# A change to a kernel

A Trainium2 kernel in raw Bass. Each change is traced through the code before it is run; then its result is given, and at the end why.

## The inputs

From the reference program:

~~~python
kernel_name = 'mk_adaln_d2_jaxref_r8_9d8ab7'
~~~

The reference program's inputs, by name, type and shape:

~~~text
L0_attn_x: float32 [8, 512, 128]
L0_attn_ln1_w: float32 [128]
L0_attn_ln1_b: float32 [128]
L0_attn_ln2_w: float32 [128]
L0_attn_ln2_b: float32 [128]
L0_attn_q_w: float32 [128, 128]
L0_attn_q_b: float32 [128]
L0_attn_k_w: float32 [128, 128]
L0_attn_k_b: float32 [128]
L0_attn_v_w: float32 [128, 128]
L0_attn_v_b: float32 [128]
L0_attn_o_w: float32 [128, 128]
L0_attn_o_b: float32 [128]
L0_attn_in_proj_w: float32 [128, 512]
L0_attn_conv_w: float32 [256, 4]
L0_attn_conv_b: float32 [256]
L0_attn_x_proj_w: float32 [256, 40]
L0_attn_dt_w: float32 [8, 256]
L0_attn_dt_b: float32 [256]
L0_attn_A_log: float32 [256, 16]
L0_attn_D_param: float32 [256]
L0_attn_ssm_out_w: float32 [256, 128]
L0_attn_mix_weight: float32 [128]
L0_attn_ffn_w1: float32 [128, 512]
L0_attn_ffn_b1: float32 [512]
L0_attn_ffn_w2: float32 [512, 128]
L0_attn_ffn_b2: float32 [128]
L0_ffn_Wr1: float32 [128, 32]
L0_ffn_br1: float32 [32]
L0_ffn_Wr2: float32 [32, 8]
L0_ffn_br2: float32 [8]
L0_ffn_Ws1: float32 [128, 512]
L0_ffn_bs1: float32 [512]
L0_ffn_Ws2: float32 [512, 128]
L0_ffn_bs2: float32 [128]
L0_ffn_We1: float32 [8, 128, 512]
L0_ffn_be1: float32 [8, 512]
L0_ffn_We2: float32 [8, 512, 128]
L0_ffn_be2: float32 [8, 128]
L0_c: float32 [8, 128]
L0_wmod: float32 [128, 768]
L1_attn_Wq: float32 [128, 128]
L1_attn_bq: float32 [128]
L1_attn_Wk: float32 [128, 128]
L1_attn_bk: float32 [128]
L1_attn_Wv: float32 [128, 128]
L1_attn_bv: float32 [128]
L1_ffn_W_r: float32 [128, 128]
L1_ffn_W_k: float32 [128, 128]
L1_ffn_W_v: float32 [128, 128]
L1_ffn_mu_r: float32 [128]
L1_ffn_mu_k: float32 [128]
L1_c: float32 [8, 128]
L1_wmod: float32 [128, 768]
~~~

## The kernel

This version passes the check below. Parts that the changes do not touch are left out, as marked.

~~~python
from contextlib import ExitStack
import concourse.bass as bass
from concourse import mybir
F32 = mybir.dt.float32
BF16 = mybir.dt.bfloat16
ALU = mybir.AluOpType
ACT = mybir.ActivationFunctionType
AX = mybir.AxisListType
P = 128
NB = 8
T = 512
EPS = 1e-5
QS = 8.0 ** -0.5
NEG = -1e30
SSM_RATE = 24.5
class Op:
    def __init__(self, eng, fn, waits, step):
        self.eng, self.fn, self.waits, self.step = eng, fn, waits, step
        self.signals = False
        self.sem = None
        self.value = 0
class Program:
    def __init__(self):
        self.queues = {e: [] for e in ("pe", "dve", "act", "pool", "sp")}
    def op(self, eng, fn, *waits, sem=None, step=1):
        flat = []
        for w in waits:
            if isinstance(w, (list, tuple)):
                flat += [x for x in w if x is not None]
            elif w is not None:
                flat.append(w)
        for w in flat:
            w.signals = True
        o = Op(eng, fn, flat, step)
        if sem is not None:
            o.sem, o.value = sem, step
        self.queues[eng].append(o)
        return o
    def number(self, sems):
        for eng, q in self.queues.items():
            n = 0
            for o in q:
                if o.sem is None and o.signals:
                    n += 1
                    o.sem, o.value = sems[eng], n
    def emit(self, eng, handle):
        seen = {}
        for o in self.queues[eng]:
            need = {}
            for w in o.waits:
                if w.value > max(seen.get(id(w.sem), 0), need.get(id(w.sem), (0, None))[0]):
                    need[id(w.sem)] = (w.value, w.sem)
            for k, (v, s) in need.items():
                handle.wait_ge(s, v)
                seen[k] = v
            ins = o.fn(handle)
            if o.value:
                ins.then_inc(o.sem, o.step)
def run_together(lead, pieces, *others):
    due = [0.0] * len(others)
    for _ in lead:
        for i, (g, n, _) in enumerate(others):
            due[i] += n / pieces
            while due[i] >= 1:
                due[i] -= 1
                next(g, None)
    for g, _, whole in others:
        if whole:
            for _ in g:
                pass
def build(nc, d, out):
    pr = Program()
    with ExitStack() as ctx:
        def sb(name, shape, dt=F32):
            return ctx.enter_context(nc.sbuf_tensor(name, shape, dt))
        bank = [ctx.enter_context(nc.psum_tensor(f"bank{i}", [P, 512], F32)) for i in range(8)]
        def pe(fn, *w):
            return pr.op("pe", fn, *w)
        def dve(fn, *w):
            return pr.op("dve", fn, *w)
        def act(fn, *w):
            return pr.op("act", fn, *w)
        def pool(fn, *w):
            return pr.op("pool", fn, *w)
        ndma = [0]
        def dma(dst, src, *w, eng="sp"):
            s = ctx.enter_context(nc.semaphore(f"s_dma{ndma[0]}"))
            ndma[0] += 1
            return pr.op(eng, lambda e: e.dma_start(dst, src), *w, sem=s, step=16)
        def mm(o, l, r, *w, start=True, stop=True, pos=None):
            return pe(lambda e: e.matmul(o, l, r, start=start, stop=stop, tile_position=pos, skip_group_check=True), *w)
        def tr(o, i, idn, *w):
            return pe(lambda e: e.transpose(o, i, idn), *w)
        def actv(o, i, f, *w, scale=1.0, bias=0.0):
            return act(lambda e: e.activation(o, i, f, scale=scale, bias=bias), *w)
        def table(name, *w):
            return act(lambda e: e.preload_act_table_set(name), *w)
        def tt(eng, o, a, b, op, *w):
            return pr.op(eng, lambda e: e.tensor_tensor(o, a, b, op), *w)
        def ts(eng, o, a, s1, s2, op0, op1, *w):
            if s2 is None:
                return pr.op(eng, lambda e: e.tensor_scalar(o, a, s1, None, op0), *w)
            return pr.op(eng, lambda e: e.tensor_scalar(o, a, s1, s2, op0, op1), *w)
        def stt(o, a, s, b, op0, op1, *w):
            return dve(lambda e: e.scalar_tensor_tensor(out=o, in0=a, scalar=s, in1=b, op0=op0, op1=op1), *w)
        free = {}
        hT = sb("hT", [P, NB, T])
        nT = sb("nT", [P, NB, T])
        big = sb("big", [P, 2, NB, 2, T])
        xc = big[:, 0]
        zg = big[:, 1]
        ident = sb("ident", [P, P])
        cmat = sb("cmat", [P, P])
        omat = sb("omat", [P, P])
        ones = sb("ones", [1, P])
        mask = sb("mask", [P, 512], BF16)
        seld = sb("seld", [P, P])
        epsc = sb("epsc", [P, 1])
        stg = nT[:, 3, :]
        vrow = stg[:, 384:512]
        vcol = sb("vcol", [P, P])
# ... lines 122 to 124 left out
        qbs = sb("qbs", [P, 1])
        On = sb("On", [P, 2, T])
        win = On[:, 0, :]
        cw = sb("cw", [P, 2, 4])
        wxp = sb("wxp", [P, 2, 40])
        wdt = sb("wdt", [8, 256])
        alog = sb("alog", [P, 2, 16])
        wso = sb("wso", [P, 2, P])
        wr1 = sb("wr1", [P, 32])
        br1 = sb("br1", [32, 1])
        wr2 = sb("wr2", [33, 8])
        bsum = sb("bsum", [33, P])
        crow = stg[0:16, 0:P]
        cT = sb("cT", [P, 16])
        mod = sb("mod", [P, 2, 6, NB])
        gab = sb("gab", [P, 4, NB])
        gtmp = sb("gtmp", [P, 3, 4, NB])
        avec = sb("avec", [P, 4])
        woT = stg[:, 256:384]
        xin = xc.rearrange("p a b c -> p (a b c)")[:, 0:4096].rearrange("p (n c) -> p n c", c=P)
        xd = d["L0_attn_x"].rearrange("b (n p) c -> b p n c", p=P)
        l_x = [dma(xin[:, 4 * b:4 * b + 4, :], xd[b]) for b in range(NB)]
        ROWS = [("ln1_w", "L0_attn_ln1_w", 1), ("ln1_b", "L0_attn_ln1_b", 1), ("ln2_w", "L0_attn_ln2_w", 1),
                ("ln2_b", "L0_attn_ln2_b", 1), ("o_b", "L0_attn_o_b", 1), ("v_b", "L0_attn_v_b", 1),
                ("conv_b", "L0_attn_conv_b", 2), ("dt_b", "L0_attn_dt_b", 2), ("D", "L0_attn_D_param", 2),
                ("mix", "L0_attn_mix_weight", 1), ("ffn_b1", "L0_attn_ffn_b1", 4), ("ffn_b2", "L0_attn_ffn_b2", 1),
                ("bs1", "L0_ffn_bs1", 4), ("be1", "L0_ffn_be1", 32), ("mu_r", "L1_ffn_mu_r", 1),
                ("mu_k", "L1_ffn_mu_k", 1), ("q_b", "L0_attn_q_b", 1), ("k_b", "L0_attn_k_b", 1)]
        v0 = pool(lambda e: e.memset(vrow, 0.0))
        l_rows = [v0]
        at = {}
        n = 0
        for k, name, m in ROWS:
            src = d[name]
            src = src.rearrange("e (m c) -> (e m) c", c=P) if len(src.shape) == 2 else src.rearrange("(m c) -> m c", c=P)
            at[k] = n
            l_rows.append(dma(vrow[n:n + m, :], src, v0, eng="act"))
            n += m
        NR = n
        def col(k, j=0):
            return vcol[:, at[k] + j:at[k] + j + 1]
        l_c = [dma(crow[0:8, :], d["L0_c"]), dma(crow[8:16, :], d["L1_c"])]
        wm = nT[:, 0:3, :].rearrange("p a b -> p (a b)").rearrange("p (l k c) -> p l k c", l=2, k=6)
        l_wm = [dma(wm[:, 0], d["L0_wmod"].rearrange("p (k c) -> p k c", k=6)),
                dma(wm[:, 1], d["L1_wmod"].rearrange("p (k c) -> p k c", k=6))]
# ... lines 170 to 178 left out
        z0 = [pool(lambda e: e.memset(wo[:], 0.0))]
        c_id0 = pool(lambda e: e.memset(ident[:], 0.0))
        c_id = pool(lambda e: e.affine_select(out=ident[:], in_=ident[:], compare_op=ALU.not_equal, fill=1.0, base=0,
                                              pattern=[[-1, P]], channel_multiplier=1), c_id0)
        c_om = pool(lambda e: e.memset(omat[:], 1.0 / P))
        c_cm = tt("pool", cmat[:], ident[:], omat[:], ALU.subtract, c_id, c_om)
        c_on = pool(lambda e: e.memset(ones[:], 1.0))
        c_ep = pool(lambda e: e.memset(epsc[:], EPS))
# ... lines 187 to 195 left out
        for i in range(4):
            l_wo.append(dma(wo[32 * i:32 * i + 8, :, :],
                            d["L0_attn_o_w"].rearrange("(g i d) n -> i d g n", i=4, d=8)[i], z0))
        zb = pool(lambda e: e.memset(bsum[:], 0.0))
        l_rest = {
            "wr1": dma(wr1[:], d["L0_ffn_Wr1"]),
            "br1": dma(br1[:], d["L0_ffn_br1"].rearrange("(p o) -> p o", o=1)),
            "wr2": dma(wr2[0:32, :], d["L0_ffn_Wr2"]),
            "br2": dma(wr2[32:33, :], d["L0_ffn_br2"].rearrange("(o p) -> o p", o=1)),
            "be2": dma(bsum[0:8, :], d["L0_ffn_be2"], zb),
            "bs2": dma(bsum[32:33, :], d["L0_ffn_bs2"].rearrange("(o p) -> o p", o=1), zb),
        }
        t = tr(bank[0][:, 0:NR], vrow[0:NR, :], ident[0:NR, 0:NR], l_rows, c_id)
        c_v = actv(vcol[:, 0:NR], bank[0][:, 0:NR], ACT.Copy, t)
        c_early = [t]
        t = tr(bank[1][:, 0:16], crow, ident[0:16, 0:16], l_c, c_id)
        c_cT = actv(cT[:], bank[1][:, 0:16], ACT.Silu, t)
        last = None
        for l in range(2):
            for k in range(6):
                last = mm(bank[2][:, 48 * l + 8 * k:48 * l + 8 * k + 8], wm[:, l, k, :], cT[:, 8 * l:8 * l + 8], c_cT, l_wm)
        md = actv(mod[:].rearrange("p l k b -> p (l k b)"), bank[2][:, 0:96], ACT.Copy, last)
        free["wm"] = [last, md] + c_early
        sc = [ts("dve", mod[:, :, k, :], mod[:, :, k, :], 1.0, None, ALU.add, None, md) for k in (1, 4)]
        g = mod[:].rearrange("p l (u k) b -> p l u k b", u=2)[:, :, :, 2, :]
# ... lines 221 to 228 left out
        c_mod = [c_g] + sc
        def gate(j, b):
            return gab[:, j, b:b + 1]
        sgm = actv(avec[:, 0:1], col("mix"), ACT.Sigmoid, c_v)
        om1 = ts("dve", avec[:, 1:2], avec[:, 0:1], -1.0, 1.0, ALU.mult, ALU.add, sgm)
        t = t_wo = mm(bank[3][:, 0:2], woT, vcol[:, at["v_b"]:at["v_b"] + 2], l_woT, c_v)
        t = ts("dve", avec[:, 2:3], bank[3][:, 0:1], col("o_b"), None, ALU.add, None, t)
        c_av = [om1, tt("dve", avec[:, 3:4], avec[:, 2:3], avec[:, 0:1], ALU.mult, t, sgm)]
        ea = actv(alog[:], alog[:], ACT.Exp, l_al)
        c_A = ts("dve", alog[:], alog[:], -1.0, None, ALU.mult, None, ea)
        c_qb = ts("dve", qbs[:], col("q_b"), QS, None, ALU.mult, None, c_v)
        r_x = [None] * NB
        for b in range(NB):
            bk = bank[4 + b % 4]
            for j in range(4):
                t = tr(bk[:, P * j:P * j + P], xin[:, 4 * b + j, :], ident[:], l_x[b], c_id, free.get(f"b{4 + b % 4}"))
            if b % 2:
                r_x[b] = actv(hT[:, b, :], bk[:], ACT.Copy, t)
            else:
                r_x[b] = dve(lambda e, b=b, bk=bk: e.tensor_copy(hT[:, b, :], bk[:]), t)
            free[f"b{4 + b % 4}"] = [r_x[b]]
        free["xin"] = r_x
        lsq = sb("lsq", [P, 2, T])
        lrs = sb("lrs", [P, 2, T])
        for i in range(8):
            free.setdefault(f"b{i}", [c_v, c_cT, md, c_av[1]] + r_x)
        ln_n = [0]
        def layer_norm(dst, src, scale, shift, b0, *w, dst_free=None, fold=None):
            i = ln_n[0] % 2
            ln_n[0] += 1
            c = mm(bank[b0][:], cmat[:], src, c_cm, free[f"b{b0}"], *w)
            s = actv(lsq[:, i, :], bank[b0][:], ACT.Square, c, free.get(f"lsq{i}"))
            v = mm(bank[b0 + 1][:], omat[:], lsq[:, i, :], s, c_om, free[f"b{b0 + 1}"])
            free[f"lsq{i}"] = [v]
            g1 = actv(lrs[:, i, :], bank[b0 + 1][:], ACT.Ln, v, c_ep, free.get(f"lrs{i}"), bias=epsc[:])
            free[f"b{b0 + 1}"] = [g1]
            g2 = actv(lrs[:, i, :], lrs[:, i, :], ACT.Exp, g1, scale=-0.5)
            xcen, rstd = bank[b0][:], lrs[:, i, :]
            if fold:
                xcen, rstd = [a.rearrange("p (s j) -> p s j", s=fold) for a in (xcen, rstd)]
            o = stt(dst, xcen, scale, rstd, ALU.mult, ALU.mult, g2, dst_free)
            free[f"b{b0}"] = [o]
            free[f"lrs{i}"] = [o]
            return ts("pool", dst, dst, shift, None, ALU.add, None, o)
        table("natural_log_exp_and_others")
        r_h = [None] * NB
        r_n = [None] * NB
        for b in range(NB):
            r_h[b] = layer_norm(hT[:, b, :], hT[:, b, :], mod[:, 0, 1, b:b + 1], mod[:, 0, 0, b:b + 1], 2 * (b % 4),
                                r_x[b], c_mod, md)
        for b in range(NB):
            r_n[b] = layer_norm(nT[:, b, :], hT[:, b, :], col("ln1_w"), col("ln1_b"), 2 * (b % 4),
                                r_h[b], dst_free=free["wm"] + [t_wo])
        r_xc = [[None, None] for _ in range(NB)]
# ... lines 283 to 303 left out
        def tmp(name, shape, dt=F32):
            return scr.enter_context(nc.sbuf_tensor(name, shape, dt))
        QK = tmp("QK", [P, 2, 3, 4, T], BF16)
# ... lines 307 to 311 left out
        PT = tmp("PT", [P, 3, T])
        Os = tmp("Os", [P, T])
        rdn = lrs
        parts_d = [nc.dram_tensor(f"parts{i}", (2, 3, P, T), BF16, kind="Internal").ap() for i in range(2)]
        s_pw = [ctx.enter_context(nc.semaphore(f"s_pw{i}")) for i in range(2)]
        s_pr = [ctx.enter_context(nc.semaphore(f"s_pr{i}")) for i in range(3)]
        s_mr = [ctx.enter_context(nc.semaphore(f"s_mr{i}")) for i in range(2)]
        count = {}
        def dmas(sem, pairs, *w, eng="sp"):
            count[id(sem)] = count.get(id(sem), 0) + 16 * len(pairs)
            ops = [pr.op(eng, lambda e, a=a, c=c: e.dma_start(a, c), *w, sem=sem, step=16) for a, c in pairs]
            for o in ops:
                o.value = count[id(sem)]
            return ops[-1]
        zi = [pool(lambda e: e.memset(Vb[:], 0.0)), pool(lambda e: e.memset(mrow[:], 1.0))]
        zi.append(pool(lambda e: e.memset(Vb[:].rearrange("p a t h j -> p (a t h) j")[:, :, 8:9], 1.0), zi[0]))
        s_on = ctx.enter_context(nc.semaphore("s_on"))
# ... lines 329 to 331 left out
        def take():
            k = ring[0] % 3
            ring[0] += 1
            return k
# ... lines 336 to 404 left out
        late = []
        later = []
        tick = [0]
        def weigh(b, g, parts, sl, ready):
            k = 3 + g % 2
            for i, kj, off in parts:
                n = T - P * kj
                m = mm(bank[k][32 * i:32 * i + 32, P * kj:T], Vb[:, b % 2, kj, 4 * g + i, :],
                       PT[:, sl, off:off + n], ready, r_v[b], free[f"b{k}"] if kj == 0 else None,
                       start=(kj == 0), stop=(kj == 3), pos=(0, 32 * i))
            free[f"PT{sl}"] = [m]
            return m
# ... lines 417 to 445 left out
        def settle(n):
            while len(late) > n:
                b, g, parts, sl, ready, end = late.pop(0)
                m = weigh(b, g, parts, sl, ready)
                if end:
                    if g == 3:
                        free[f"V{b % 2}"] = [m]
                    later.append(normalise(b, g, m))
            for x in list(later):
                if next(x, 0) == 0:
                    later.remove(x)
# ... lines 457 to 499 left out
        def take2():
            k = 5 + ring2[0] % 3
            ring2[0] += 1
            return k
# ... lines 504 to 567 left out
            def spread(n):
                sl = n % 2
                return tt("pool", dBx[:, sl], dtxT[:], bc[:, :, n:n + 1].broadcast_to([P, 4, 256]), ALU.mult,
                          r_dx, e2, free.get(f"dBx{sl}"))
# ... lines 572 to 620 left out
        def chain(*gens):
            for x in gens:
                yield from x
        def drain(gen):
            for _ in gen:
                pass
        def prepare(u):
            if u % 2 == 0:
                yield from project(u // 2)
            fetch(u)
            yield
        NU = 2 * NB
        ssm = chain(*[state_space(b) for b in range(NB)])
        drain(prepare(0))
        run_together(maxima(0), 33, (prepare(1), 1, True), (ssm, 8, False))
        for u in range(NU):
            others = [(ssm, SSM_RATE, False)]
            if u + 1 < NU:
                others.append((maxima(u + 1), 43, True))
            if u + 2 < NU:
                others.append((prepare(u + 2), 18 if u % 2 == 0 else 20, True))
            run_together(attend(u), 20, *others)
        while late or later:
            settle(0)
        drain(ssm)
        r_sm = [h_last[b][0] for b in range(NB)]
        scr.close()
        xT = sb("xT", [P, NB, T])
        done4 = r_sm + [pr.queues[e][-1] for e in ("pe", "dve", "act", "pool")]
        scr = ExitStack()
        we1 = big[:, 0].rearrange("p b h t -> p (b h t)")[:, 0:4096].rearrange("p (e i) -> p e i", e=8)
        we2 = big[:, 0].rearrange("p b h t -> p (b h t)")[:, 4096:8192].rearrange("p (e k n) -> p e k n", e=8, k=4)
        l_e1 = dma(we1, d["L0_ffn_We1"].rearrange("e c i -> c e i"), done4)
        l_e2 = dma(we2, d["L0_ffn_We2"].rearrange("e (k p) n -> p e k n", p=P), done4)
        hid = tmp("hid", [P, 2, 4, T])
        xin2 = tmp("xin2", [P, 2, 4, P])
        w1 = tmp("w1", [P, 512])
        w2 = tmp("w2", [P, 4, P])
        ws1 = tmp("ws1", [P, 512])
        ws2 = tmp("ws2", [P, 4, P])
        l_rest["w1"] = dma(w1[:], d["L0_attn_ffn_w1"], done4)
        l_rest["w2"] = dma(w2[:], d["L0_attn_ffn_w2"].rearrange("(k p) n -> p k n", p=P), done4)
        l_rest["ws1"] = dma(ws1[:], d["L0_ffn_Ws1"], done4)
        l_rest["ws2"] = dma(ws2[:], d["L0_ffn_Ws2"].rearrange("(k p) n -> p k n", p=P), done4)
        for i in range(8):
            free[f"b{i}"] = free[f"b{i}"] + done4
        r_h2 = [layer_norm(nT[:, b, :], hT[:, b, :], col("ln2_w"), col("ln2_b"), 2 * (b % 4), r_sm[b], done4)
                for b in range(NB)]
        r_x2 = [None] * NB
        pend = []
        def ffn_down(b, gl):
            k = 6 + b % 2
            for c in range(4):
                m = mm(bank[k][:], w2[:, c, :], hid[:, b % 2, c, :], gl[c], l_rest["w2"], free[f"b{k}"], start=(c == 0), stop=(c == 3))
            free[f"hid{b % 2}"] = [m]
            a = stt(hT[:, b, :], bank[k][:], col("ffn_b2"), hT[:, b, :], ALU.add, ALU.add, m, r_h2[b])
            l = dma(xin2[:, b % 2], xd[b], free.get(f"xin2{b % 2}"), done4)
            for j in range(4):
                m = tr(bank[k][:, P * j:P * j + P], xin2[:, b % 2, j, :], ident[:], l, a)
            free[f"xin2{b % 2}"] = [m]
            r_x2[b] = stt(xT[:, b, :], hT[:, b, :], gate(0, b), bank[k][:], ALU.mult, ALU.add, m, a, c_g, done4)
            free[f"b{k}"] = [r_x2[b]]
        u = 0
        for b in range(NB):
            gl = []
            for c in range(4):
                k = u % 6
                u += 1
                m = mm(bank[k][:], w1[:, P * c:P * c + P], nT[:, b, :], r_h2[b], l_rest["w1"], free[f"b{k}"])
                x = actv(hid[:, b % 2, c, :], bank[k][:], ACT.Gelu, m, free.get(f"hid{b % 2}"), done4, bias=col("ffn_b1", c))
                free[f"b{k}"] = [x]
                gl.append(x)
            free[f"nT{b}"] = [m]
            pend.append((b, gl))
            if len(pend) > 1:
                ffn_down(*pend.pop(0))
        ffn_down(*pend.pop(0))
        table("natural_log_exp_and_others")
        r_h3 = [layer_norm(nT[:, b, :], xT[:, b, :], mod[:, 0, 4, b:b + 1], mod[:, 0, 3, b:b + 1], 2 * (b % 3), r_x2[b],
                           dst_free=free[f"nT{b}"]) for b in range(NB)]
        hr = tmp("hr", [33, 2, T])
        lg = tmp("lg", [P, 32, 8])
        pb_ = tmp("pb_", [P, 32, 8])
        oh = tmp("oh", [P, 32, 8])
        pk = tmp("pk", [P, 32, 8])
        wgt = tmp("wgt", [P, 32, 8])
        iot = tmp("iot", [P, 8])
        st = tmp("st", [P, 8, 32])
        iot_i = tmp("iot_i", [P, 8], mybir.dt.int32)
        h1 = dve(lambda e: e.memset(hr[32:33, :, :], 1.0), done4)
        io = pool(lambda e: e.iota(iot_i[:], pattern=[[-1, 8]], base=8, channel_multiplier=0), done4)
        io = pool(lambda e: e.tensor_copy(iot[:], iot_i[:]), io)
        for b in range(NB):
            k = b % 4
            m = mm(bank[k][0:32, :], wr1[:], nT[:, b, :], r_h3[b], l_rest["wr1"], free[f"b{k}"])
            x = ts("dve", hr[0:32, b % 2, :], bank[k][0:32, :], br1[:, 0:1], 0.0, ALU.add, ALU.max, m, l_rest["br1"],
                   free.get(f"hr{b % 2}"), done4)
            free[f"b{k}"] = [x]
            for j in range(4):
                m = mm(bank[5][:, 32 * b + 8 * j:32 * b + 8 * j + 8], hr[:, b % 2, P * j:P * j + P], wr2[:],
                       x, h1, l_rest["wr2"], l_rest["br2"], free["b5"])
            free[f"hr{b % 2}"] = [m]
        lgf = lg[:].rearrange("p t e -> p (t e)")
        x = dve(lambda e: e.tensor_copy(lgf, bank[5][:, 0:256]), m, done4)
        free["b5"] = [x]
        def bcast(a):
            return a.rearrange("p (t o) -> p t o", o=1).broadcast_to([P, 32, 8])
        def red(dst, src, op, *w):
            return dve(lambda e: e.tensor_reduce(dst, src, AX.X, op), *w)
        x = red(st[:, 0, :], lg[:], ALU.max, x)
        x = tt("dve", lg[:], lg[:], bcast(st[:, 0, :]), ALU.subtract, x)
        x = actv(pb_[:], lg[:], ACT.Exp, x)
        x = red(st[:, 1, :], pb_[:], ALU.add, x)
# ... lines 734 to 740 left out
        y1 = tt("dve", oh[:], iob, bcast(st[:, 4, :]), ALU.is_equal, y)
        y = stt(pb_[:].rearrange("p t e -> p (t e)"), oh[:].rearrange("p t e -> p (t e)"), -4.0,
                pb_[:].rearrange("p t e -> p (t e)"), ALU.mult, ALU.add, y1)
        y = red(st[:, 5, :], pb_[:], ALU.max, y)
# ... lines 745 to 747 left out
        z = tt("dve", pk[:], iob, bcast(st[:, 6, :]), ALU.is_equal, z)
        y = tt("dve", st[:, 7, :], st[:, 5, :], st[:, 3, :], ALU.subtract, y)
        y = actv(st[:, 0, :], st[:, 7, :], ACT.Exp, y, scale=0.5)
        y = ts("dve", st[:, 1, :], st[:, 0, :], 1.0, None, ALU.add, None, y)
        y = dve(lambda e: e.reciprocal(st[:, 2, :], st[:, 1, :]), y)
        y2 = tt("dve", st[:, 4, :], st[:, 0, :], st[:, 2, :], ALU.mult, y, y1)
        z = tt("dve", pk[:], pk[:], bcast(st[:, 4, :]), ALU.mult, z, y2)
        y = tt("dve", oh[:], oh[:], bcast(st[:, 2, :]), ALU.mult, y)
        r_w = tt("dve", wgt[:], oh[:], pk[:], ALU.add, y, z)
        wT = tmp("wT", [33, NB, T])
        wT0 = pool(lambda e: e.memset(wT[:], 0.0), done4)
        wT1 = dve(lambda e: e.memset(wT[32:33, :, :], 1.0), wT0)
        r_wT = []
        for b in range(NB):
            k = b % 4
            for j in range(4):
                m = tr(bank[k][0:8, P * j:P * j + P], wgt[:, 4 * b + j, :], ident[:], r_w, free[f"b{k}"])
            x = actv(wT[0:8, b, :], bank[k][0:8, :], ACT.Copy, m, wT1)
            free[f"b{k}"] = [x]
            r_wT.append(x)
        acc = tmp("acc", [P, 2, 4, P])
        r_x3 = [None] * NB
        last_acc = {}
        def down(b, e, gl):
            sl = (9 * b + (e + 1) % 9) % 2
            k = 6 + sl
            for j in range(4):
                for c in range(4):
                    r = ws2[:, c, :] if e == 8 else we2[:, e, c, :]
                    m = mm(bank[k][:, P * j:P * j + P], hid[:, sl, c, P * j:P * j + P], r, gl, l_e2, l_rest["ws2"], free[f"b{k}"],
                           start=(c == 0), stop=(c == 3 and e < 8))
                if e == 8:
                    m = mm(bank[k][:, P * j:P * j + P], wT[:, b, P * j:P * j + P], bsum[:], r_wT[b], l_rest["be2"],
                           l_rest["bs2"], wT1, start=False, stop=True)
            free[f"hid{sl}"] = [m]
            av = acc[:, b % 2]
            if e == 8:
                x = dve(lambda q: q.tensor_copy(av.rearrange("p j n -> p (j n)"), bank[k][:]), m, free.get(f"acc{b % 2}"))
                last_acc[b] = [x] * 4
            else:
                for j in range(4):
                    x = stt(av[:, j, :], bank[k][:, P * j:P * j + P], wgt[:, 4 * b + j, e:e + 1], av[:, j, :], ALU.mult,
                            ALU.add, m, last_acc[b][j], r_w)
                    last_acc[b][j] = x
            free[f"b{k}"] = [x]
        def finish(b):
            k = 5
            for j in range(4):
                m = tr(bank[k][:, P * j:P * j + P], acc[:, b % 2, j, :], ident[:], last_acc[b], free[f"b{k}"])
            free[f"acc{b % 2}"] = [m]
            r_x3[b] = stt(xT[:, b, :], bank[k][:], gate(1, b), xT[:, b, :], ALU.mult, ALU.add, m, r_h3[b])
            free[f"b{k}"] = [r_x3[b]]
        late = []
        u = 0
        for b in range(NB):
            for e in [8] + list(range(8)):
                sl = (9 * b + (e + 1) % 9) % 2
                gl = []
                for c in range(4):
                    k = u % 5
                    u += 1
                    lw = ws1[:, P * c:P * c + P] if e == 8 else we1[:, e, P * c:P * c + P]
                    bias = col("bs1", c) if e == 8 else col("be1", 4 * e + c)
                    m = mm(bank[k][:], lw, nT[:, b, :], r_h3[b], l_rest["ws1"], l_e1, free[f"b{k}"])
                    x = actv(hid[:, sl, c, :], bank[k][:], ACT.Silu, m, free.get(f"hid{sl}"), bias=bias)
                    free[f"b{k}"] = [x]
                    gl.append(x)
                late.append((b, e, gl))
                if len(late) > 1:
                    w = late.pop(0)
                    down(*w)
                    if w[1] == 7:
                        finish(w[0])
        down(*late.pop(0))
        finish(NB - 1)
        scr.close()
        done6 = r_x3 + [pr.queues[e][-1] for e in ("pe", "dve", "act", "pool")]
        scr = ExitStack()
        for i in range(8):
            free[f"b{i}"] = free[f"b{i}"] + done6
        table("natural_log_exp_and_others")
        n4 = nT[:].rearrange("p b t -> p (b t)").rearrange("p (r s t j) -> p r s t j", r=4, s=8, t=2)
        r_h4 = [layer_norm(n4[:, b // 2, :, b % 2, :], xT[:, b, :], mod[:, 1, 1, b:b + 1], mod[:, 1, 0, b:b + 1],
                           2 * (b % 4), r_x3[b], done6, fold=8)
                for b in range(NB)]
        lw0 = tmp("lw0", [P, 6, P])
        lwT = tmp("lwT", [P, 6, P])
        brow = tmp("brow", [1, 3 * P])
        W6 = ["L1_attn_Wq", "L1_attn_Wk", "L1_attn_Wv", "L1_ffn_W_r", "L1_ffn_W_k", "L1_ffn_W_v"]
        l_w6 = [dma(lw0[:, i, :], d[w], done6) for i, w in enumerate(W6)]
        l_b3 = [dma(brow[0:1, P * i:P * i + P], d[w].rearrange("(o c) -> o c", o=1), done6)
                for i, w in enumerate(["L1_attn_bq", "L1_attn_bk", "L1_attn_bv"])]
        for i in range(6):
            m = tr(bank[i // 4][:, P * (i % 4):P * (i % 4) + P], lw0[:, i, :], ident[:], l_w6, free[f"b{i // 4}"])
        lwf = lwT[:].rearrange("p a b -> p (a b)")
        c_lw = [actv(lwf[:, 0:512], bank[0][:], ACT.Copy, m, done6), actv(lwf[:, 512:768], bank[1][:, 0:256], ACT.Copy, m, done6)]
        free["b0"] = [c_lw[0]]
        free["b1"] = [c_lw[1]]
# ... lines 846 to 855 left out
        for pr_ in range(4):
# ... lines 857 to 896 left out
            for s_ in range(8):
# ... lines 898 to 903 left out
                free[f"prodv{w}"] = [z]
                ol.append(z)
            free["scs"] = [x]
            free[f"qkv{sl}"] = [x]
            for half in range(2):
                k = 4 + half
                for j in range(4):
                    m = tr(bank[k][:, P * j:P * j + P], oat[:, 4 * half + j, :], ident[:], ol, free[f"b{k}"])
                for j in range(4):
                    s_ = 4 * half + j
                    dst = big4[:, s_, :, 2 * pr_:2 * pr_ + 2].rearrange("p j t -> p t j")
                    x = stt(dst, bank[k][:, P * j:P * j + P].rearrange("p (t j) -> p t j", t=2), gate(2, s_), dst,
                            ALU.mult, ALU.add, m, r_x4[s_], r_h4[s_])
                    r_x4[s_] = [x]
                free[f"b{k}"] = [x]
            free["oat"] = [m]
        att_done = [pr.queues["pe"][-1]]
        r_h5 = [layer_norm(hT[:, b, :], xT[:, b, :], mod[:, 1, 4, b:b + 1], mod[:, 1, 3, b:b + 1], 2 * (b % 3), r_x4[b], done6)
                for b in range(NB)]
        fl = zg.rearrange("p b h t -> p (b h t)")
        mu1 = tmp("mu1", [P, 2])
        xr = fl[:, 0:2048].rearrange("p (s i t) -> p s i t", s=2, i=2)
        rr = fl[:, 2048:3072].rearrange("p (s t) -> p s t", s=2)
        kk = fl[:, 3072:4096].rearrange("p (s t) -> p s t", s=2)
        oo = fl[:, 4096:5120].rearrange("p (s j c) -> p s j c", s=2, j=4)
        um = [ts("dve", mu1[:, i:i + 1], col(n_), -1.0, 1.0, ALU.mult, ALU.add, c_v, done6) for i, n_ in enumerate(("mu_r", "mu_k"))]
        stores = []
        od = out.rearrange("b (n p) c -> b p n c", p=P)
        u = 0
        for b in range(NB):
            s = b % 2
            mixd = []
            for i, n_ in enumerate(("mu_r", "mu_k")):
                x = actv(xr[:, s, i, :], hT[:, b, :], ACT.Copy, r_h5[b], free.get(f"xr{s}"), done6, scale=col(n_))
                x = stt(xr[:, s, i, 1:T], hT[:, b, 0:T - 1], mu1[:, i:i + 1], xr[:, s, i, 1:T], ALU.mult, ALU.add, x, um)
                mixd.append(x)
            ks = [(u + i) % 6 for i in range(3)]
            u += 3
            m = mm(bank[ks[0]][:], lwT[:, 3, :], xr[:, s, 0, :], mixd[0], c_lw, free[f"b{ks[0]}"])
            r1 = actv(rr[:, s, :], bank[ks[0]][:], ACT.Sigmoid, m, free.get(f"rr{s}"), done6)
            free[f"b{ks[0]}"] = [r1]
            m = mm(bank[ks[1]][:], lwT[:, 4, :], xr[:, s, 1, :], mixd[1], free[f"b{ks[1]}"])
            free[f"xr{s}"] = [m]
            k1 = actv(kk[:, s, :], bank[ks[1]][:], ACT.Relu, m, free.get(f"kk{s}"), done6)
            free[f"b{ks[1]}"] = [k1]
            k2 = tt("pool", kk[:, s, :], kk[:, s, :], kk[:, s, :], ALU.mult, k1)
            m = mm(bank[ks[2]][:], lwT[:, 5, :], kk[:, s, :], k2, free[f"b{ks[2]}"])
            free[f"kk{s}"] = [m]
            x = tt("dve", rr[:, s, :], bank[ks[2]][:], rr[:, s, :], ALU.mult, m, r1)
# ... lines 953 to 963 left out
        sems = {e: ctx.enter_context(nc.semaphore(f"s_{e}")) for e in pr.queues}
# ... lines 965 to 967 left out
        def _(e):
            pr.emit("pe", e)
        @block.vector
        def _(e):
            pr.emit("dve", e)
        @block.scalar
        def _(e):
            pr.emit("act", e)
        @block.gpsimd
        def _(e):
            pr.emit("pool", e)
        @block.sync
        def _(e):
            pr.emit("sp", e)
            for w in stores:
                e.wait_ge(w.sem, w.value)
        scr.close()
_INS = ['L0_attn_x', 'L0_attn_ln1_w', 'L0_attn_ln1_b', 'L0_attn_ln2_w', 'L0_attn_ln2_b', 'L0_attn_q_w', 'L0_attn_q_b',
# ... lines 986 to 992 left out
def kernel(**inputs):
# ... lines 994 to 999 left out
    for name in _INS:
        a = _np.ascontiguousarray(inputs[name])
        arrays[f"in_{name}_dram"] = a
        args[name] = nc.dram_tensor(f"in_{name}_dram", a.shape, _mybir.dt.from_np(a.dtype), kind="ExternalInput").ap()
    out = nc.dram_tensor("out_0_dram", (8, 512, 128), _mybir.dt.float32, kind="ExternalOutput").ap()
# ... lines 1005 to 1008 left out
~~~

## The check

Each version is built for the chip and then run in the instruction-level simulator with its race detector on. The run must end, and the outputs must be finite and agree with the reference within bounds. A version can fail by a data race, a semaphore race, a deadlock, NaN or inf, wrong values, a read of memory that it has not written, or a refusal by the build. The simulator fills memory that was never written with NaN and refuses most reads of bytes that still belong to an earlier tile.

## Change 1, to the kernel above

~~~diff
--- before.py
+++ after.py
@@ -3,6 +3,7 @@
 from concourse import mybir
 F32 = mybir.dt.float32
 BF16 = mybir.dt.bfloat16
+F32R = mybir.dt.float32r
 ALU = mybir.AluOpType
 ACT = mybir.ActivationFunctionType
 AX = mybir.AxisListType
@@ -23,10 +24,11 @@
     def __init__(self):
         self.queues = {e: [] for e in ("pe", "dve", "act", "pool", "sp")}
     def op(self, eng, fn, *waits, sem=None, step=1):
-        flat = []
-        for w in waits:
+        flat, todo = [], list(waits)
+        while todo:
+            w = todo.pop(0)
             if isinstance(w, (list, tuple)):
-                flat += [x for x in w if x is not None]
+                todo += w
             elif w is not None:
                 flat.append(w)
         for w in flat:
@@ -106,9 +108,6 @@
         free = {}
         hT = sb("hT", [P, NB, T])
         nT = sb("nT", [P, NB, T])
-        big = sb("big", [P, 2, NB, 2, T])
-        xc = big[:, 0]
-        zg = big[:, 1]
         ident = sb("ident", [P, P])
         cmat = sb("cmat", [P, P])
         omat = sb("omat", [P, P])
@@ -140,8 +139,13 @@
         gab = sb("gab", [P, 4, NB])
         gtmp = sb("gtmp", [P, 3, 4, NB])
         avec = sb("avec", [P, 4])
+        lsq = sb("lsq", [P, 2, T])
+        lrs = sb("lrs", [P, 2, T])
+        scr0 = ExitStack()
+        xc = scr0.enter_context(nc.sbuf_tensor("xc", [P, NB, 2, T], F32))
+        zg = scr0.enter_context(nc.sbuf_tensor("zg", [P, NB, 2, T], F32))
         woT = stg[:, 256:384]
-        xin = xc.rearrange("p a b c -> p (a b c)")[:, 0:4096].rearrange("p (n c) -> p n c", c=P)
+        xin = xc[:].rearrange("p a b c -> p (a b c)")[:, 0:4096].rearrange("p (n c) -> p n c", c=P)
         xd = d["L0_attn_x"].rearrange("b (n p) c -> b p n c", p=P)
         l_x = [dma(xin[:, 4 * b:4 * b + 4, :], xd[b]) for b in range(NB)]
         ROWS = [("ln1_w", "L0_attn_ln1_w", 1), ("ln1_b", "L0_attn_ln1_b", 1), ("ln2_w", "L0_attn_ln2_w", 1),
@@ -248,8 +252,6 @@
                 r_x[b] = dve(lambda e, b=b, bk=bk: e.tensor_copy(hT[:, b, :], bk[:]), t)
             free[f"b{4 + b % 4}"] = [r_x[b]]
         free["xin"] = r_x
-        lsq = sb("lsq", [P, 2, T])
-        lrs = sb("lrs", [P, 2, T])
         for i in range(8):
             free.setdefault(f"b{i}", [c_v, c_cT, md, c_av[1]] + r_x)
         ln_n = [0]
@@ -645,34 +647,85 @@
         drain(ssm)
         r_sm = [h_last[b][0] for b in range(NB)]
         scr.close()
+        scr0.close()
         xT = sb("xT", [P, NB, T])
         done4 = r_sm + [pr.queues[e][-1] for e in ("pe", "dve", "act", "pool")]
         scr = ExitStack()
-        we1 = big[:, 0].rearrange("p b h t -> p (b h t)")[:, 0:4096].rearrange("p (e i) -> p e i", e=8)
-        we2 = big[:, 0].rearrange("p b h t -> p (b h t)")[:, 4096:8192].rearrange("p (e k n) -> p e k n", e=8, k=4)
-        l_e1 = dma(we1, d["L0_ffn_We1"].rearrange("e c i -> c e i"), done4)
-        l_e2 = dma(we2, d["L0_ffn_We2"].rearrange("e (k p) n -> p e k n", p=P), done4)
-        hid = tmp("hid", [P, 2, 4, T])
         xin2 = tmp("xin2", [P, 2, 4, P])
-        w1 = tmp("w1", [P, 512])
-        w2 = tmp("w2", [P, 4, P])
-        ws1 = tmp("ws1", [P, 512])
-        ws2 = tmp("ws2", [P, 4, P])
-        l_rest["w1"] = dma(w1[:], d["L0_attn_ffn_w1"], done4)
-        l_rest["w2"] = dma(w2[:], d["L0_attn_ffn_w2"].rearrange("(k p) n -> p k n", p=P), done4)
-        l_rest["ws1"] = dma(ws1[:], d["L0_ffn_Ws1"], done4)
-        l_rest["ws2"] = dma(ws2[:], d["L0_ffn_Ws2"].rearrange("(k p) n -> p k n", p=P), done4)
+        we1h = tmp("we1h", [P, 10, 512], F32R)
+        we1l = tmp("we1l", [P, 10, 512], F32R)
+        we2h = tmp("we2h", [P, 10, 4, P], F32R)
+        we2l = tmp("we2l", [P, 10, 4, P], F32R)
+        stage = tmp("stage", [P, 6, 512])
+        r_we = [None] * 10
+        for i, e in enumerate([9, 8] + list(range(8))):
+            s1, s2 = stage[:, 2 * (i % 3), :], stage[:, 2 * (i % 3) + 1, :].rearrange("p (k n) -> p k n", k=4)
+            a1, a2 = {9: (d["L0_attn_ffn_w1"], d["L0_attn_ffn_w2"]), 8: (d["L0_ffn_Ws1"], d["L0_ffn_Ws2"])}.get(e) or \
+                (d["L0_ffn_We1"][e], d["L0_ffn_We2"][e])
+            ld = [dma(s1, a1, done4, free.get(f"stage{i % 3}")),
+                  dma(s2, a2.rearrange("(k p) n -> p k n", p=P), done4, free.get(f"stage{i % 3}"))]
+            x1 = dve(lambda q, e=e, s1=s1: q.tensor_copy(we1h[:, e, :], s1), ld, done4)
+            x2 = dve(lambda q, e=e, s2=s2: q.tensor_copy(we2h[:, e], s2), ld, done4)
+            x1 = tt("dve", we1l[:, e, :], s1, we1h[:, e, :].bitcast(F32), ALU.subtract, x1)
+            x2 = tt("dve", we2l[:, e], s2, we2h[:, e].bitcast(F32), ALU.subtract, x2)
+            free[f"stage{i % 3}"] = r_we[e] = [x1, x2]
         for i in range(8):
             free[f"b{i}"] = free[f"b{i}"] + done4
         r_h2 = [layer_norm(nT[:, b, :], hT[:, b, :], col("ln2_w"), col("ln2_b"), 2 * (b % 4), r_sm[b], done4)
                 for b in range(NB)]
         r_x2 = [None] * NB
-        pend = []
-        def ffn_down(b, gl):
-            k = 6 + b % 2
+        x3 = tmp("x3", [P, 2, 2, T], F32R)
+        hh = tmp("hh", [P, 6, T], F32R)
+        hl = tmp("hl", [P, 6, T], F32R)
+        full = lsq
+        def pass3(o, a, b, first, last, *w):
+            mm(o, a[0], b[0], *w, start=first, stop=False)
+            mm(o, a[0], b[1], start=False, stop=False)
+            return mm(o, a[1], b[0], start=False, stop=last)
+        units = [0]
+        r_split = {}
+        def split(b, *w):
+            x = dve(lambda e, b=b: e.tensor_copy(x3[:, b % 2, 0, :], nT[:, b, :]), w, free.get(f"x3{b % 2}"), done4)
+            y = tt("dve", x3[:, b % 2, 1, :], nT[:, b, :], x3[:, b % 2, 0, :].bitcast(F32), ALU.subtract, x)
+            free[f"nT{b}"] = [y]
+            r_split[b] = [x, y]
+        def up(b, e, i, c):
+            k = (4 * i + c) % 6
+            f = c % 2
+            cs = slice(P * c, P * c + P)
+            m = pass3(bank[k][:], (we1h[:, e, cs], we1l[:, e, cs]), (x3[:, b % 2, 0, :], x3[:, b % 2, 1, :]),
+                      True, True, r_split[b], r_we[e], free[f"b{k}"])
+            free[f"x3{b % 2}"] = [m]
+            bias = col("ffn_b1", c) if e == 9 else col("bs1", c) if e == 8 else col("be1", 4 * e + c)
+            fn = ACT.Gelu if e == 9 else ACT.Silu
+            x = actv(full[:, f, :], bank[k][:], fn, m, free.get(f"lsq{f}"), bias=bias)
+            y = actv(hh[:, k, :], bank[k][:], fn, m, free.get(f"hh{k}"), bias=bias)
+            free[f"b{k}"] = [y]
+            z = tt("dve", hl[:, k, :], full[:, f, :], hh[:, k, :].bitcast(F32), ALU.subtract, x, y, free.get(f"hh{k}"))
+            free[f"lsq{f}"] = [z]
+            return [y, z]
+        def down(b, e, i, c, ready):
+            k, o = (4 * i + c) % 6, 6 + i % 2
+            m = pass3(bank[o][:], (we2h[:, e, c, :], we2l[:, e, c, :]), (hh[:, k, :], hl[:, k, :]),
+                      c == 0, c == 3 and e != 8, ready, free[f"b{o}"])
+            free[f"hh{k}"] = [m]
+            return m
+        queue = []
+        def expert(b, e, end, *w):
+            cur, prev = None, queue.pop(0) if queue else None
+            if b is not None:
+                cur = (b, e, units[0], end, [])
+                units[0] += 1
             for c in range(4):
-                m = mm(bank[k][:], w2[:, c, :], hid[:, b % 2, c, :], gl[c], l_rest["w2"], free[f"b{k}"], start=(c == 0), stop=(c == 3))
-            free[f"hid{b % 2}"] = [m]
+                if cur:
+                    cur[4].append(up(b, e, cur[2], c))
+                if prev:
+                    m = down(prev[0], prev[1], prev[2], c, prev[4][c])
+            if prev:
+                prev[3](prev[0], prev[1], 6 + prev[2] % 2, m)
+            if cur:
+                queue.append(cur)
+        def ffn_end(b, e, k, m):
             a = stt(hT[:, b, :], bank[k][:], col("ffn_b2"), hT[:, b, :], ALU.add, ALU.add, m, r_h2[b])
             l = dma(xin2[:, b % 2], xd[b], free.get(f"xin2{b % 2}"), done4)
             for j in range(4):
@@ -680,25 +733,14 @@
             free[f"xin2{b % 2}"] = [m]
             r_x2[b] = stt(xT[:, b, :], hT[:, b, :], gate(0, b), bank[k][:], ALU.mult, ALU.add, m, a, c_g, done4)
             free[f"b{k}"] = [r_x2[b]]
-        u = 0
         for b in range(NB):
-            gl = []
-            for c in range(4):
-                k = u % 6
-                u += 1
-                m = mm(bank[k][:], w1[:, P * c:P * c + P], nT[:, b, :], r_h2[b], l_rest["w1"], free[f"b{k}"])
-                x = actv(hid[:, b % 2, c, :], bank[k][:], ACT.Gelu, m, free.get(f"hid{b % 2}"), done4, bias=col("ffn_b1", c))
-                free[f"b{k}"] = [x]
-                gl.append(x)
-            free[f"nT{b}"] = [m]
-            pend.append((b, gl))
-            if len(pend) > 1:
-                ffn_down(*pend.pop(0))
-        ffn_down(*pend.pop(0))
+            split(b, r_h2[b])
+            expert(b, 9, ffn_end)
+        expert(None, None, None)
         table("natural_log_exp_and_others")
         r_h3 = [layer_norm(nT[:, b, :], xT[:, b, :], mod[:, 0, 4, b:b + 1], mod[:, 0, 3, b:b + 1], 2 * (b % 3), r_x2[b],
                            dst_free=free[f"nT{b}"]) for b in range(NB)]
-        hr = tmp("hr", [33, 2, T])
+        hr = On[0:33]
         lg = tmp("lg", [P, 32, 8])
         pb_ = tmp("pb_", [P, 32, 8])
         oh = tmp("oh", [P, 32, 8])
@@ -754,8 +796,8 @@
         z = tt("dve", pk[:], pk[:], bcast(st[:, 4, :]), ALU.mult, z, y2)
         y = tt("dve", oh[:], oh[:], bcast(st[:, 2, :]), ALU.mult, y)
         r_w = tt("dve", wgt[:], oh[:], pk[:], ALU.add, y, z)
-        wT = tmp("wT", [33, NB, T])
-        wT0 = pool(lambda e: e.memset(wT[:], 0.0), done4)
+        wT, wrow = hT[0:33], hT[64:65]
+        wT0 = pool(lambda e: e.memset(wT, 0.0), r_x2)
         wT1 = dve(lambda e: e.memset(wT[32:33, :, :], 1.0), wT0)
         r_wT = []
         for b in range(NB):
@@ -765,61 +807,36 @@
             x = actv(wT[0:8, b, :], bank[k][0:8, :], ACT.Copy, m, wT1)
             free[f"b{k}"] = [x]
             r_wT.append(x)
-        acc = tmp("acc", [P, 2, 4, P])
+        prd = lrs
+        acc = stage[:, 0:2, :]
+        wbc = stage[:, 2:6, :]
         r_x3 = [None] * NB
         last_acc = {}
-        def down(b, e, gl):
-            sl = (9 * b + (e + 1) % 9) % 2
-            k = 6 + sl
-            for j in range(4):
-                for c in range(4):
-                    r = ws2[:, c, :] if e == 8 else we2[:, e, c, :]
-                    m = mm(bank[k][:, P * j:P * j + P], hid[:, sl, c, P * j:P * j + P], r, gl, l_e2, l_rest["ws2"], free[f"b{k}"],
-                           start=(c == 0), stop=(c == 3 and e < 8))
-                if e == 8:
-                    m = mm(bank[k][:, P * j:P * j + P], wT[:, b, P * j:P * j + P], bsum[:], r_wT[b], l_rest["be2"],
-                           l_rest["bs2"], wT1, start=False, stop=True)
-            free[f"hid{sl}"] = [m]
-            av = acc[:, b % 2]
+        r_wb = {}
+        def moe_end(b, e, k, m):
             if e == 8:
-                x = dve(lambda q: q.tensor_copy(av.rearrange("p j n -> p (j n)"), bank[k][:]), m, free.get(f"acc{b % 2}"))
-                last_acc[b] = [x] * 4
+                m = mm(bank[k][:], bsum[:], wT[:, b, :], r_wT[b], l_rest["be2"], l_rest["bs2"], wT1, start=False, stop=True)
+                x = actv(acc[:, b % 2, :], bank[k][:], ACT.Copy, m, free.get(f"acc{b % 2}"), r_we)
+                last_acc[b] = x
             else:
-                for j in range(4):
-                    x = stt(av[:, j, :], bank[k][:, P * j:P * j + P], wgt[:, 4 * b + j, e:e + 1], av[:, j, :], ALU.mult,
-                            ALU.add, m, last_acc[b][j], r_w)
-                    last_acc[b][j] = x
+                x = tt("dve", prd[:, e % 2, :], bank[k][:], wbc[:, e % 4, :], ALU.mult, m, r_wb[b, e], free.get(f"lrs{e % 2}"))
+                free[f"wbc{e % 4}"] = [x]
+                last_acc[b] = tt("pool", acc[:, b % 2, :], acc[:, b % 2, :], prd[:, e % 2, :], ALU.add, x, last_acc[b])
+                free[f"lrs{e % 2}"] = [last_acc[b]]
             free[f"b{k}"] = [x]
-        def finish(b):
-            k = 5
-            for j in range(4):
-                m = tr(bank[k][:, P * j:P * j + P], acc[:, b % 2, j, :], ident[:], last_acc[b], free[f"b{k}"])
-            free[f"acc{b % 2}"] = [m]
-            r_x3[b] = stt(xT[:, b, :], bank[k][:], gate(1, b), xT[:, b, :], ALU.mult, ALU.add, m, r_h3[b])
-            free[f"b{k}"] = [r_x3[b]]
-        late = []
-        u = 0
+            if e == 7:
+                r_x3[b] = stt(xT[:, b, :], acc[:, b % 2, :], gate(1, b), xT[:, b, :], ALU.mult, ALU.add, last_acc[b], r_h3[b])
+                free[f"acc{b % 2}"] = [r_x3[b]]
         for b in range(NB):
+            split(b, r_h3[b])
+            r_row = dma(wrow, wT[0:8, b, :], r_wT[b], free.get("wrow"), r_x2)
             for e in [8] + list(range(8)):
-                sl = (9 * b + (e + 1) % 9) % 2
-                gl = []
-                for c in range(4):
-                    k = u % 5
-                    u += 1
-                    lw = ws1[:, P * c:P * c + P] if e == 8 else we1[:, e, P * c:P * c + P]
-                    bias = col("bs1", c) if e == 8 else col("be1", 4 * e + c)
-                    m = mm(bank[k][:], lw, nT[:, b, :], r_h3[b], l_rest["ws1"], l_e1, free[f"b{k}"])
-                    x = actv(hid[:, sl, c, :], bank[k][:], ACT.Silu, m, free.get(f"hid{sl}"), bias=bias)
-                    free[f"b{k}"] = [x]
-                    gl.append(x)
-                late.append((b, e, gl))
-                if len(late) > 1:
-                    w = late.pop(0)
-                    down(*w)
-                    if w[1] == 7:
-                        finish(w[0])
-        down(*late.pop(0))
-        finish(NB - 1)
+                if e < 8:
+                    r_wb[b, e] = pool(lambda q, e=e: q.partition_broadcast(wbc[:, e % 4, :], wrow[0:1, e, :], P), r_row,
+                                      free.get(f"wbc{e % 4}"), r_we)
+                    free["wrow"] = [r_wb[b, e]]
+                expert(b, e, moe_end)
+        expert(None, None, None)
         scr.close()
         done6 = r_x3 + [pr.queues[e][-1] for e in ("pe", "dve", "act", "pool")]
         scr = ExitStack()
@@ -920,7 +937,7 @@
         att_done = [pr.queues["pe"][-1]]
         r_h5 = [layer_norm(hT[:, b, :], xT[:, b, :], mod[:, 1, 4, b:b + 1], mod[:, 1, 3, b:b + 1], 2 * (b % 3), r_x4[b], done6)
                 for b in range(NB)]
-        fl = zg.rearrange("p b h t -> p (b h t)")
+        fl = tmp("fl", [P, 5120])
         mu1 = tmp("mu1", [P, 2])
         xr = fl[:, 0:2048].rearrange("p (s i t) -> p s i t", s=2, i=2)
         rr = fl[:, 2048:3072].rearrange("p (s t) -> p s t", s=2)
~~~

### Trace

1. The diff, hunk by hunk.
- `F32R` is defined.
- `Program.op` flattens nested wait lists to any depth.
- `big` is removed; `xc` and `zg` become tensors in `scr0`; `lsq` and `lrs` are allocated earlier; `xin` views `xc[:]`.
- `scr0.close()` precedes `xT`. New: `we1h/we1l/we2h/we2l` (F32R), `stage` [P,6,512], staged loads split on DVE, `r_we`.
- `x3`, `hh`, `hl` (F32R), `full = lsq`, `pass3`, `split`, `up` (banks 0-5), `down` (banks 6-7), `expert`, `ffn_end`.
- The FFN loop uses `expert(b, 9, ffn_end)`; `hr` aliases `On[0:33]`.
- `wT` aliases `hT[0:33]`, `wrow` aliases `hT[64:65]`.
- `prd = lrs`; `acc` and `wbc` lie in `stage`; `moe_end`, the DMA `r_row`, `partition_broadcast`.
- `fl` becomes its own tensor.

2. Space per partition in the expert phase, in KiB. Persistent: `hT` 16, `nT` 16, `xT` 16, `On` 4, `lsq` 4, `lrs` 4, the printed small tensors about 8.2, so 68.2. Scratch: four weight tensors 80, `stage` 12, `xin2` 4, `x3` 8, `hh` and `hl` 24, router tiles 6, so 134. The sum is about 202.2 against about 208 usable (the Trainium skill, SBUF — State Buffer). Lines 122 to 124 are left out, so the total is not exact. The printed part leaves about 6 KiB.

3. Left-out code: project, state_space, attend and the rest are not printed; no finding rests on them.

4. Staging loop. Trip i=0 (e=9) uses `stage` rows 0 and 1, i=3 (e=1) rows 0 and 1 again, i=9 (e=7) the same. Can the reload overwrite a row still being read? The DMA waits `free.get(f"stage{i % 3}")`, the two subtractions of trip i-3, and each subtraction waits its own copy `x1` or `x2`. The first loads wait `done4`. That closes it. All ten slots e=0..9 are written before any `up` reads them, and `up` waits `r_we[e]`.

5. `down` reads `we2h[:, e, c, :]` and `we2l` with waits `ready, free[f"b{o}"]` only. `ready` holds `y`, which waits the `up` matmul `m`, whose first pass waited `r_we[e] = [x1, x2]`. `x2` is the `we2l` subtraction and waited the `we2h` copy, so the chain of semaphores covers both.

6. Operand legality. DVE and ScalarE write F32R into SBUF, and no DMA has an F32R destination, so no casting DMA sits on the SP queue. For e=8 the bank 6/7 group is twelve float32r matmuls and one fp32 matmul `mm(bank[k][:], bsum[:], wT[:, b, :], ..., start=False)`; only c=0 has `start=True`. Whether an F32R engine output is allowed, the Trainium skill does not say. This stays open.

7. `up`, trip i=0, c=0: `k = 0`, `f = 0`.
- `x = actv(full[:, 0, :], bank[0], fn, m, free.get("lsq0"))`. `lsq0` holds the layer-norm matmul `v`, the last reader.
- `y = actv(hh[:, 0, :], bank[0], fn, m, free.get("hh0"))`, None on this trip. The bytes are fresh scratch that attention-phase tiles held; `m` waited `free["b0"]` and `r_split`, which descend from `done4`.
- `free["b0"] = [y]` omits `x`. Can the next matmul into bank 0 (i=1, c=2) overwrite while `x` still reads? `x` and `y` are consecutive ScalarE instructions, and the Trainium skill (PSUM — Partial Sum Buffer) states that ScalarE's queue is strict FIFO and that an increment attached to an engine instruction fires at its completion. The skill states no completion order for ScalarE outright. A second path exists: `z` waits `x`, and `down(0, c=0)` waits `z` and is issued on PE before `up(1, c=1)` and `up(1, c=2)`. That closes this trip.
- Middle trip i=4, c=2: k=0. The previous user of bank 0 is i=3, c=0; `down(3, 0)` is issued after `up(4, 0)`, before `up(4, 2)`, and waits that `z`. For i=1, c=2 (k=0) the next user is i=3, c=0, after all of `down(1, ·)`. The pipeline closes every steady trip.

8. `hh` ring. Unit 0 fills k=0..3, unit 1 fills 4, 5, 0, 1. `up(1, 2)` writes k=0 after `down(0, 0)` set `free["hh0"]`; `up(1, 3)` writes k=1 after `down(0, 1)`. Unit 2 fills 2, 3, 4, 5: `up(2, 0)` follows `down(0, 2)`, `up(2, 2)` writes k=4 after `down(1, 0)`. No slot is overwritten unread, and every wait names an operation traced earlier, so no cycle forms.

9. `x3`. `split(b)` waits `free["x3{b%2}"]`, the last `up` matmul of b-2; matmuls complete in program order by the Trainium skill (TensorE: Matmul & The Clock Gate). `free["nT{b}"] = [y]` guards the `r_h3` write, and `y` waited `x`.

10. Phase ends. After unit 7 the flush `expert(None, None, None)` runs `down(7, ·)`, which wait each `z`, ahead of the `r_h3` matmuls on PE. Those norms write `lsq` after `free["lsq{i}"] = [z]`. Banks 6 and 7 are released by `r_x2[b]`.

11. `hr = On[0:33]`: the memset of row 32 and the writes of rows 0-31 wait `done4`; all 33 rows are written before `wr2` matmuls read them.

12. `wT0` waits `r_x2`, the last readers of `hT`; the `r_h2` norm reads precede through `a`, which waits `r_h2[b]`. `wT1` waits `wT0`, the copies wait `wT1`. Rows 0-32 are all written.

13. `r_row = dma(wrow, wT[0:8, b, :], ...)`: destination [1, 8, 512], source [8, 512], both 4096 elements. It waits `r_wT[b]`, `r_x2` and `free["wrow"]`, which is only the e=7 broadcast. Are broadcasts e=0..6 finished reading? GpSimd cores run first-in first-out each, and the e=7 completion needs all eight cores, so each has passed the earlier ones. Directly, e=7 waits `wbc3`, hence broadcast e=3; the add for e=5, ahead of e=7 on the Pool queue, waits a product `x` that waits `r_wb[b, 5]`, which covers e=4 and e=5; e=6 rests on queue order alone. How `partition_broadcast` treats a source at partition 64, and whether it needs a library load, the Trainium skill does not say.

14. `wbc`. At b=0, e=4 the broadcast waits `free["wbc0"]`, set in `moe_end(0, 0)` during `expert(0, 1)`. At b=1, e=0 slot 0 was freed by (0, 4); slot 3 by (0, 7), traced in `expert(1, 8)`. First writes wait `r_we`.

15. `acc` and `prd`. The e=8 copy waits `r_we` and `free["acc"]`; Pool adds chain through `last_acc`; `prd` waits `free["lrs{e%2}"]`. `done6` holds `r_x3` and the last Pool operation, a follower of the last `r_row`, so the `r_h5` write to `hT` is ordered.

16. Values. `down` yields [feature, token]; `wbc` carries per-token weights on all partitions; `bsum` as stationary gives weighted `be2` plus `bs2`; `gate(1, b)` applies per feature. `pass3` drops only low times low. `fl` is written slice by slice after `done6`.

17. Weighing. No fault is certain from the printed lines. The riskiest new access is the rewrite of `wrow` against broadcast e=6, closed by `free["wrow"] = [r_wb[b, e]]`. The open risks, in order: a build refusal of `partition_broadcast`, the F32R outputs or the one-partition DMA, then a race report on `wrow`. The forecast is a pass, held loosely.

Verdict before the run: it passes the check (chance of passing: 50 in 100).

### Result

The version failed with a data race.

~~~text
RaceCondition: Serialization hazard (Pool instruction with Q7 core 0 reading SBUF partitions 64-79 then Pool instruction with Q7 core 4 reading SBUF partitions 64-79): the earlier instruction is Pool instruction #611 and engine Pool is only synchronized with Pool instructions through #610 when the current instruction issues; two Q7 cores both reading, or both writing, the same 16 SBUF partitions at the same time can corrupt data and hang the Pool engine (seen on trn2 hardware). Make the Pool engine wait for the earlier instruction's completion before it issues the current one.
Earlier instruction:
I-18936 :  PL PartitionBroadcast out=[dt.float32@stage_set+1536:[[3072, 128], [1, 512]]] in=[dt.float32@hT_set+262656:[[4096, 1], [1, 512]]] isa_opcode=240 verify=True op_name=PartitionBroadcast _channels=128  update:S[s_pool]++1
Current instruction:
I-18939 :  PL TensorTensor wait:S[s_act]>=996 out=[dt.float32@stage_set:[[3072, 128], [1, 512]]] in=[dt.float32@stage_set:[[3072, 128], [1, 512]], dt.float32@lrs_set:[[1024, 128], [1, 512]]] op=AluOpType.add  update:S[s_pool]++1
~~~

## Trying a fix

The message pairs `PartitionBroadcast` #611, reading `hT` at partition 64, with a later `TensorTensor`, the accumulating add in `moe_end`. Q7 cores count from the operand's start partition, so `wrow = hT[64:65]` gives partitions 64-79 to core 0, while the add over 128 partitions gives them to core 4. `expert(b, e, moe_end)` traces the add for e-1 after broadcast e. The add waits `x` and `last_acc[b]`, neither descending from that broadcast: synchronization stops at #610. The `wrow` placement set this off. The reverse order has the same slip: a broadcast waits a `wbc` slot's old reader, not the newest add. Both instructions need the completion of the preceding Pool instruction. Waiting at both places needs no other 16 KiB row at partition 0 and keeps the layout.

~~~diff
--- before.py
+++ after.py
@@ -822,5 +822,6 @@
                 x = tt("dve", prd[:, e % 2, :], bank[k][:], wbc[:, e % 4, :], ALU.mult, m, r_wb[b, e], free.get(f"lrs{e % 2}"))
                 free[f"wbc{e % 4}"] = [x]
-                last_acc[b] = tt("pool", acc[:, b % 2, :], acc[:, b % 2, :], prd[:, e % 2, :], ALU.add, x, last_acc[b])
+                last_acc[b] = tt("pool", acc[:, b % 2, :], acc[:, b % 2, :], prd[:, e % 2, :], ALU.add, x, last_acc[b],
+                                 pr.queues["pool"][-1])
                 free[f"lrs{e % 2}"] = [last_acc[b]]
             free[f"b{k}"] = [x]
@@ -834,5 +835,5 @@
                 if e < 8:
                     r_wb[b, e] = pool(lambda q, e=e: q.partition_broadcast(wbc[:, e % 4, :], wrow[0:1, e, :], P), r_row,
-                                      free.get(f"wbc{e % 4}"), r_we)
+                                      free.get(f"wbc{e % 4}"), r_we, pr.queues["pool"][-1])
                     free["wrow"] = [r_wb[b, e]]
                 expert(b, e, moe_end)
~~~

Each wait names the operation just before it in the Pool queue, so every broadcast and add starts after its Pool predecessor has completed, across batch boundaries too. The operation is looked up before the new one is appended, so there is no self-wait and no cycle. No space is added. The chain also covers broadcasts e=4..6 before `wrow` is rewritten. Code after the first hazard has not been reached, so a later race or a value error may remain; a pass is likelier. Chance of passing: 77 in 100.

The patched version passed the check.

The pass confirms that the two waits clear the report and that no later fault shows; the patched version was not run on a chip. It cures the fault and keeps `wrow` at partition 64, giving up overlap between neighbouring broadcasts and adds. "Both instructions need the completion of the preceding Pool instruction" is too wide: broadcast e=1 follows broadcast e=0, which core 0 also reads. Neither hunk was tested alone.

## Why change 1 failed

The deciding rule, that two Q7 cores must not both read, or both write, the same 16 partitions at the same time, comes from the message. The Trainium skill (GPSIMD Engine Reference) states that consecutive Pool instructions are no barrier between cores. Before the change the expert loop issued no Pool instruction: `down` and `finish` worked on PE and DVE, so no such pair existed. The message reports corruption and hangs on trn2.

The trace in hindsight. Step 15 passed over the fault: "Pool adds chain through `last_acc`". It checked the add's data waits and not its neighbour on the Pool queue, where `r_wb[0, 1]` is missing from the waits of the first add.

Step 13 noted "a source at partition 64" and left it. It did not ask which core reads that partition.

Step 17 is wrong where it calls the rewrite of `wrow` the riskiest new access. The reported pair is the read of `wrow` by broadcast e=1 and the first add's read of partitions 64-79, and the step's list of open risks leaves it out.

Step 13's count of waits holds: broadcast e=7 waits `wbc3`, and e=4..6 wait `wbc0` to `wbc2` ahead of it on the Pool queue, so e=0..3 have ended before e=7 issues. It weighed only the DMA's rewrite of `wrow` against the broadcasts, not the Pool adds beside them. For that rewrite, the patched version also orders e=6 before e=7 by completion, through the waits on the add between them. The run did not report the rewrite, which lies after the point of the failure.

To carry over. When a change adds a GpSimd compute instruction, such as `partition_broadcast`, count the Q7 cores from each operand's start partition. Where another Pool instruction, before or after it, reads a 16-partition slice that this one reads, or writes a slice that this one writes, from a different core, check that the later instruction issues only after the earlier one has completed. Different tensors and read-only access do not close the question.
